# A change to a kernel

A Trainium2 kernel in Tile. Each change is traced through the code before it is run; then its result is given, and at the end why.

## The inputs

The reference program's inputs, by name, type and shape:

~~~text
L0_attn_x: float32 [16, 256, 128]
L0_attn_Wq: float32 [128, 128]
L0_attn_bq: float32 [128]
L0_attn_Wk: float32 [128, 32]
L0_attn_bk: float32 [32]
L0_attn_Wv: float32 [128, 32]
L0_attn_bv: float32 [32]
L0_attn_Wo: float32 [128, 128]
L0_attn_bo: float32 [128]
L0_attn_g1: float32 [128]
L0_attn_b1: float32 [128]
L0_attn_Wf1: float32 [128, 512]
L0_attn_bf1: float32 [512]
L0_attn_Wf2: float32 [512, 128]
L0_attn_bf2: float32 [128]
L0_attn_g2: float32 [128]
L0_attn_b2: float32 [128]
L0_ffn_gate_w: float32 [8, 128]
L0_ffn_w1: float32 [8, 448, 128]
L0_ffn_w2: float32 [8, 128, 448]
L0_ffn_w3: float32 [8, 448, 128]
~~~

## The kernel

This version passes the check below. Parts that the changes do not touch are left out, as marked.

~~~python
from contextlib import ExitStack
import numpy as np
import concourse.bass as bass
import concourse.tile as tile
from concourse import mybir
from concourse._compat import with_exitstack
from concourse.bass import ts
from concourse.masks import make_identity
F32 = mybir.dt.float32
BF16 = mybir.dt.bfloat16
F16 = mybir.dt.float16
I32 = mybir.dt.int32
AF = mybir.ActivationFunctionType
ALU = mybir.AluOpType
AX = mybir.AxisListType
B, T, D = 16, 256, 128
H, KVH, HD = 16, 4, 8
GRP = H // KVH
WIN = 32
DFF = 512
E, F = 8, 448
EPS = 1e-5
JITTER2 = 0.02
NEG = -(2.0**100)
BELOW_ALL = -3e38
P = 128
R = 2
NB = B // R
BT = R * T // P
RQ = 4
NQ = B // RQ
QB = RQ // R
NU = 2
UT = NB // NU * BT
SB = T // WIN
GD = KVH * HD
KEYS = 2 * WIN
NFC = 4
FT = F - 3 * P
NDF = DFF // P
NTOK = B * T
TT = NTOK // P
TOP = 2
NSLOT = TOP * TT + E - 1
SG = 4
NW_BUF = 3
WCH = 4
ROW = D + 2
WEXP = 2 * F + NFC * D
WQ, WK, WKS, WV = 0, 256, 288, 320
NW = 352
COLS = ["g1", "b1", "g2", "b2"]
def _packs(*groups):
    out = []
    for g in groups:
        parts, c0 = {}, 0
        for name, *shape in g:
            parts[name] = (c0, shape)
            c0 += int(np.prod(shape))
        out.append({"parts": parts, "width": c0})
    return out
PACKS = _packs(
# ... lines 63 to 71 left out
def attn_moe_kernel(ctx: ExitStack, tc: tile.TileContext, a: dict, out: bass.AP):
    nc = tc.nc
    const = ctx.enter_context(tc.tile_pool(name="const", bufs=1))
    sb = ctx.enter_context(tc.tile_pool(name="sb", bufs=2))
    sm = ctx.enter_context(tc.tile_pool(name="sm", bufs=3))
    dram = ctx.enter_context(tc.tile_pool(name="dram", bufs=1, space=bass.MemoryType.DRAM))
    pa = ctx.enter_context(tc.tile_pool(name="pa", bufs=5, space=bass.MemoryType.PSUM))
    ph = ctx.enter_context(tc.tile_pool(name="ph", bufs=2, space=bass.MemoryType.PSUM))
    py = ctx.enter_context(tc.tile_pool(name="py", bufs=1, space=bass.MemoryType.PSUM))
    def bc(ap, axis, n):
        shape = list(ap.shape)
        shape.insert(axis, n)
        return ap.unsqueeze(axis).to_broadcast(shape)
    def bank(name):
        return pa.tile([P, 512], F32, tag="pa", name=name)
    def quarter(r):
        return slice(32 * r, 32 * r + 32)
# ... lines 89 to 91 left out
    def pack(k, where, tag=None):
        t = where.tile(
            [P, PACKS[k]["width"]], F32, tag=tag or f"pack{k}", name=f"pack{k}", bufs=1
        )
        nc.sync.dma_start(t, a[f"pack{k}"])
        for name, (c0, shape) in PACKS[k]["parts"].items():
            v = t[:, c0 : c0 + int(np.prod(shape))]
            if len(shape) == 2:
                v = v.rearrange("p (a b) -> p a b", b=shape[1])
            packs[name] = v
    xs = [sb.tile([P, BT, D], F32, tag="x", name=f"x_{n}", bufs=NB) for n in range(NB)]
# ... lines 103 to 109 left out
    gate, cols, first, lower = (packs[k] for k in ("gate", "cols", "first", "lower"))
    tile_start, keep, spare = (packs[k] for k in ("tile_start", "keep", "spare"))
    numbers = packs["numbers"]
    wall, cosk, sink = (packs[k] for k in ("wall", "cosk", "sink"))
# ... lines 114 to 116 left out
    ident = const.tile([P, P], F32, tag="ident", name="ident")
    make_identity(nc, ident)
    ones = const.tile([P, P], F32, tag="ones", name="ones")
    nc.vector.memset(ones, 1.0)
    eps = const.tile([P, 2], F32, tag="eps", name="eps")
    nc.vector.memset(eps[:, 0:1], EPS)
    nc.vector.memset(eps[:, 1:2], EPS * EPS)
    power = const.tile([P, QB * BT], F32, tag="power", name="power")
    nc.vector.memset(power, -0.5)
    def col(name):
        k = COLS.index(name)
        return cols[:, k : k + 1]
    table = dram.tile([NTOK, ROW], F32, tag="table", name="table")
# ... lines 130 to 132 left out
    def after(i, last, why):
        tc.add_manual_dep(
            i.ins, last.ins.name,
            mybir.DependencyInfo(mybir.DependencyClass.Sync, mybir.DependencyReason.DATA),
            reason=why,
        )
    def add(*some):
        for i in some:
            for last in adds[-1]:
                after(i, last, "they may share rows")
        adds.append(some)
    def stats(src, n, name):
        st = sm.tile([P, n, 6], F32, tag=f"ln_st{n}", name=f"st_{name}", bufs=1)
        mv = sm.tile([P, n, 2], F32, tag=f"ln_mv{n}", name=f"mv_{name}")
        for t in range(n):
            nc.vector.bn_stats(st[:, t, :], src(t))
        for t in range(n):
            nc.vector.bn_aggr(mv[:, t, :], st[:, t, :])
        return mv
    def small(n, tag, name):
        return sm.tile([P, n], F32, tag=f"ln_{tag}{n}", name=f"{tag}_{name}")
    sg = const.tile([P, TT], F32, tag="sg", name="sg")
    counts = const.tile([P, NU, E], F32, tag="counts", name="counts")
    hots = const.tile([P, TOP, TT, E], F32, tag="hots", name="hots")
    places = const.tile([P, TT, E], F32, tag="places", name="places")
    number_of = const.tile([P, TT], F16, tag="number_of", name="number_of")
# ... lines 159 to 161 left out
    def tokens(n):
        return lambda t: xs[n][:, t, :]
    def moments(u):
        n = UT
        st = sm.tile([P, n, 6], F32, tag="st_all", name=f"st_{u}", bufs=2)
# ... lines 167 to 170 left out
        m2 = sm.tile([P, n], F32, tag="m2", name=f"m2_{u}", bufs=2)
        dv = sm.tile([P, 2, n], F32, tag="dv", name=f"dv_{u}", bufs=2)
# ... lines 173 to 177 left out
        roots = sm.tile([P, 2, n], F32, tag="roots", name=f"roots_{u}", bufs=2)
# ... lines 179 to 182 left out
        r = const.tile([P, 2, n], F32, tag=f"r{u}", name=f"r_{u}")
        nc.vector.reciprocal(r, roots)
        sh = const.tile([P, 2, n], F32, tag=f"sh{u}", name=f"sh_{u}")
# ... lines 186 to 188 left out
        nc.vector.tensor_tensor(sg[:, ts(u, n)], roots[:, 1], r[:, 0], ALU.mult)
    def norm_on(eng, dst, src, scale, shift):
        if eng is nc.scalar:
            nc.scalar.activation(dst, src, AF.Identity, bias=shift, scale=scale)
        else:
            eng.tensor_scalar(dst, src, scale, shift, ALU.mult, ALU.add)
    def rows_in(u, some, eng):
        r, sh = norm[u]
        if u not in xns:
            xns[u] = sb.tile([P, UT, ROW], F32, tag="xn", name=f"xn_{u}", bufs=NU)
        for t in some:
            norm_on(
                eng, xns[u][:, t, 0:D], xs[(u * UT + t) // BT][:, t % BT, :],
                r[:, 0, t : t + 1], sh[:, 0, t : t + 1],
            )
    def turn(n, engines):
        u, k = divmod(n, NB // NU)
        r, sh = norm[u]
        rows = sb.tile([P, BT, D], F32, tag="rows", name=f"rows_n{n}", bufs=4)
# ... lines 208 to 216 left out
        nT[n] = sb.tile([P, BT * P], F32, tag="nT", name=f"nT_{n}", bufs=NB)
# ... lines 218 to 222 left out
    def by_token(u):
        g = sb.tile([P, BT * P], F32, tag="gT", name=f"g_{u}", bufs=5)
        nc.scalar.copy(g, routed[u])
        pg = ph.tile([P, BT, NB // NU, 32], F32, tag="ph", name=f"pg_{u}")
        for t in range(BT):
            nc.tensor.transpose(pg[:, t].rearrange("p k e -> p (k e)"), g[:, ts(t, P)], ident)
        routed[u] = pg
    def tmp(shape, tag, name, dt=F32):
        return sm.tile([P, *shape], dt, tag=f"r_{tag}", name=f"{tag}_{name}", bufs=NU)
    def route(u):
        pg = routed.pop(u)
        s, dif, ex, fac = (
            v[:, k] for v in (
                sb.tile([P, 2, TOP, UT, E], F32, tag="pT", name=f"{name}_{u}", bufs=8)
# ... lines 237 to 239 left out
        few = sb.tile([P, 4, UT * E], F32, tag="pT", name=f"few_{u}", bufs=8)
# ... lines 241 to 272 left out
        pp = ph.tile([P, 2, E * UT], F32, tag="ph", name=f"pplace_{u}")
# ... lines 274 to 296 left out
        big = sb.tile([P, TOP, UT, E], F32, tag="rope", name=f"big_{u}", bufs=3)
# ... lines 298 to 309 left out
        at = const.tile([P, 2, TOP, UT], F16, tag=f"at{u}", name=f"at_{u}")
# ... lines 311 to 335 left out
    own = const.tile([P, NSLOT], I32, tag="own", name="own")
    fresh = const.tile([P, NSLOT], I32, tag="fresh", name="fresh")
    first_of = const.tile([P, NSLOT], F32, tag="first_of", name="first_of")
    token = const.tile([P, NSLOT], I32, tag="token", name="token")
    row = const.tile([P, NSLOT], I32, tag="row", name="row")
    lane = {}
    ramp = sb.tile([P, P, UT], F16, tag="kb", name="ramp", bufs=1)
    def in_lanes(u):
        for c in range(TOP):
            tag = (("qb", "vb"), ("oT", "x2"))[u][c]
            lane[u, c] = v = sb.tile([P, P, UT], F16, tag=tag, name=f"lane_{u}_{c}", bufs=1)
            nc.vector.tensor_tensor(v, ramp, bc(found_at[u][:, 1, c], 1, P), ALU.is_equal)
    def slots():
# ... lines 349 to 364 left out
        for u in range(NU):
            big = sb.tile([P, TOP, UT, E], F32, tag="rope", name=f"base_{u}", bufs=3)
# ... lines 367 to 376 left out
        found = py.tile([P, TOP, NSLOT], F32, tag="py", name="found")
        for c in range(TOP):
            for u in range(NU):
                v = sb.tile([P, NSLOT, UT], F16, tag="gT", name=f"tile_{u}_{c}", bufs=5)
# ... lines 381 to 391 left out
        past = sb.tile([P, NSLOT, E], F32, tag="gT", name="past", bufs=5)
# ... lines 393 to 400 left out
    def tokens_of(found):
        sum_f = tmp([NSLOT], "sum_f", 0)
        nc.vector.tensor_copy(sum_f, found[:, 1])
        nc.vector.tensor_tensor(sum_f, found[:, 0], sum_f, ALU.add)
        nc.vector.scalar_tensor_tensor(token, sum_f, 0.0, sum_f, ALU.is_gt, ALU.subtract)
        nc.vector.tensor_scalar(token, token, NTOK - 1, None, ALU.bitwise_and)
        empty = tmp([NSLOT], "empty", 0)
        nc.vector.scalar_tensor_tensor(empty, sum_f, 0.0, spare, ALU.is_equal, ALU.mult)
        nc.vector.tensor_tensor(row, token, empty, ALU.add)
        nc.vector.tensor_scalar(first_of, found[:, 0], 0.0, None, ALU.not_equal)
    def number(src, high, why):
        return nc.values_load(
            src, engines=[mybir.EngineType.SP], min_val=0, max_val=high,
            skip_runtime_bounds_check_because=why,
        )
    class Experts:
        def __init__(self):
            self.group, self.w, self.xT, self.th, self.it, self.ready = {}, {}, {}, {}, {}, []
            self.p, self.wt = {}, {}
            self.its = [
                const.tile([P, NFC, P], F32, tag=f"it{k}", name=f"it_{k}") for k in range(2)
            ]
            self.ws = [
                const.tile([P, WEXP], F32, tag=f"wexp{k}", name=f"w_{k}") for k in range(NW_BUF)
            ]
            for it in self.its:
                nc.vector.memset(it[FT:P, 3], 0.0)
        def fetch(self, j):
# ... lines 429 to 431 left out
            if c == 0:
                self.group[g] = sb.tile([P, SG, ROW], F32, tag="slx", name=f"slx_{g}", bufs=3)
# ... lines 434 to 441 left out
        def notes(self, g):
            s = self.group[g]
            n = min(SG, NSLOT - g * SG)
            wt = sm.tile([P, SG], F32, tag="wt", name=f"wt_{g}")
            nc.vector.tensor_tensor(
                wt[:, 0:n], first_of[:, g * SG : g * SG + n], s[:, 0:n, D + 1], ALU.mult
            )
            nc.vector.tensor_tensor(wt[:, 0:n], wt[:, 0:n], s[:, 0:n, D], ALU.add)
            self.wt[g] = wt
# ... lines 451 to 463 left out
        def rows(self, j):
            self.px = py.tile([P, P], F32, tag="py", name=f"pxs_{j}")
            nc.tensor.transpose(self.px, self.group[j // SG][:, j % SG, 0:D], ident)
        def rows_copy(self, j):
            self.xT[j] = xT = sb.tile([P, P], F32, tag="slxT", name=f"slxT_{j}", bufs=3)
            nc.scalar.copy(xT, self.px)
        def chunks(self, name):
            return ph.tile([P, NFC, P], F32, tag="ph", name=name)
        def up(self, j, k):
            n = NFC - k
            if k == 0:
                self.p[j, 0] = self.chunks(f"p_{j}")
            for c in range(n):
                nc.tensor.matmul(
                    self.p[j, k][:, c, :], lhsT=self.w[j][:, ts(NFC * k + c, P)], rhs=self.xT[j],
                    start=True, stop=True,
                )
        def gate(self, j):
            p = self.p.pop((j, 0))
            self.th[j] = th = sb.tile([P, NFC, P], F32, tag="th", name=f"th_{j}")
            nc.scalar.activation(th, p, AF.Tanh, scale=0.5)
            nc.vector.scalar_tensor_tensor(th, th, 1.0, p, ALU.add, ALU.mult)
            self.it[j] = it = self.its[j % len(self.its)]
            nc.vector.tensor_tensor(it[0:FT, 3], p[FT:P, 3], th[0:FT, 3], ALU.mult)
        def gated(self, j):
            nc.vector.tensor_tensor(
                self.it[j][:, 0:3], self.p.pop((j, 1))[:, 0:3], self.th.pop(j)[:, 0:3], ALU.mult
            )
        def down(self, j):
            self.p[j + 1, 1] = p = self.chunks(f"y_{j}")
            if j < 0:
                return
            w, it = self.w.pop(j), self.it.pop(j)
            for c in range(NFC):
                nc.tensor.matmul(
                    p[:, 3], lhsT=it[:, c, :], rhs=w[:, 2 * F + c * D : 2 * F + (c + 1) * D],
                    start=(c == 0), stop=(c == NFC - 1),
                )
        def scaled(self, j):
            if j < 0:
                return
            y = sb.tile([P, D], F32, tag="sly", name=f"sly_{j}", bufs=7)
            c0 = j % SG
            nc.scalar.mul(y, self.p[j + 1, 1][:, 3], self.wt[j // SG][:, c0 : c0 + 1])
            self.ready.append((j, y))
        def send(self):
            if not self.ready:
# ... lines 511 to 521 left out
        def begin(self):
            self.fetched = []
            self.weights(0)
            for j in range(2 * SG):
                self.fetch(j)
            for j in range(1, NW_BUF):
                self.weights(j)
        def first_half(self, j):
            self.fetch(j + 2 * SG)
            self.send()
            self.up(j, 0)
            if j + 2 < NSLOT:
                self.rows(j + 2)
        def after_first(self, j):
            self.gate(j)
            if j + 2 < NSLOT:
                self.rows_copy(j + 2)
            if j % SG == 0 and j > 0:
                self.notes(j // SG)
        def second_half(self, j):
            self.down(j - 1)
            self.up(j, 1)
            if 0 < j and j - 1 + NW_BUF < NSLOT:
                self.weights(j - 1 + NW_BUF)
        def after_second(self, j):
            self.scaled(j - 1)
            self.gated(j)
    wallg = const.tile([P, NW], F32, tag="wallg", name="wallg")
    bias = const.tile([P, 11], F32, tag="bias", name="bias")
    bo2 = const.tile([P, D], F32, tag="bo2", name="bo2")
    wf1g = const.tile([P, DFF], F32, tag="wf1g", name="wf1g")
    bf1g = const.tile([P, NDF], F32, tag="bf1g", name="bf1g")
    ohb = const.tile([P, P], BF16, tag="ohb", name="ohb")
    mkb = const.tile([P, 6 * P], BF16, tag="mkb", name="mkb")
    def fold():
        nc.vector.tensor_scalar(wallg, wall, col("g1"), None, ALU.mult)
        nc.vector.tensor_copy(ohb, packs["oh"])
        nc.vector.tensor_copy(mkb, packs["mk"])
        yield
        pb = bank("pbias")
        for k in range(10):
            for r in range(RQ):
# ... lines 564 to 570 left out
        yield
        nc.vector.tensor_tensor(bias[:, 0:10], pb[:, 0:10], qbias[:, 0:10], ALU.add)
        nc.vector.tensor_tensor(bias[0:GD, 10:11], pb[0:GD, 10:11], qbias[0:GD, 10:11], ALU.add)
        yield
        bvr = sb.tile([GD, P], F32, tag="hT", name="bvr", bufs=1)
        nc.vector.tensor_scalar(bvr, ones[0:GD, :], bias[0:GD, 10:11], None, ALU.mult)
        nc.vector.tensor_scalar(wf1g, wf1, col("g2"), None, ALU.mult)
        yield
        po = bank("pbo")
        for j in range(GRP):
            nc.tensor.matmul(
                po[:, 0:D], lhsT=bvr, rhs=wo[0:GD, j, :], start=(j == 0), stop=(j == GRP - 1)
            )
        pf = bank("pbf")
        for c in range(NDF):
            nc.tensor.matmul(
                pf[:, c : c + 1], lhsT=wf1[:, ts(c, P)], rhs=col("b2"), start=True, stop=True
            )
        yield
        nc.vector.tensor_tensor(bo2, po[:, 0:D], bo, ALU.add)
        nc.vector.tensor_tensor(bf1g, pf[:, 0:NDF], bf1, ALU.add)
    def weave(*parts):
        parts = list(parts)
        while parts:
            for g in list(parts):
                if next(g, True):
                    parts.remove(g)
    class Task:
        def __init__(self, eng, cost, write, after, lag, key):
            self.eng, self.cost, self.write, self.key = eng, cost, write, key
            self.after = [(t, lag if t.eng != eng else 0) for t in after]
            self.opened, self.at, self.kind = [], None, None
    class Plan:
        def __init__(self, **sizes):
            self.sizes, self.rings = sizes, {k: [] for k in sizes}
            self.tasks, self.slot, self.key, self.scale = [], 0, 0.0, 1.0
            self.left = {"PE": 0.0, "DVE": 0.0, "ACT": 0.0, "POOL": 0.0}
            self.gelu, self.exps = False, 0
        def add(self, eng, cost, write, after=(), lag=1, opens=(), kind=None):
            t = Task(eng, cost, write, after, lag, self.key)
            t.kind = kind
            t.opened = [(ring, []) for ring in opens]
            if eng in ("PE", "DVE"):
                self.key += cost * self.scale
            self.tasks.append(t)
            return t
        def start(self, key, scale):
            self.key, self.scale = key, scale
        def room(self, t):
            want = {}
            for ring, _ in t.opened:
                k = len(self.rings[ring]) + want.get(ring, 0) - self.sizes[ring]
                want[ring] = want.get(ring, 0) + 1
                if k >= len(self.rings[ring]):
                    return False
                if k >= 0 and any(r.at is None for r in self.rings[ring][k]):
                    return False
            return True
        def ready(self, t):
            if t.kind == "scores" and self.gelu or t.kind == "first" and self.exps:
                return False
            return self.room(t) and all(
                d.at is not None and d.at + lag <= self.slot for d, lag in t.after
            )
        def write(self, t):
            t.write()
            t.at = self.slot
            self.left[t.eng] -= t.cost
            for ring, readers in t.opened:
                self.rings[ring].append(readers)
            if t.kind in ("first", "last"):
                self.gelu = t.kind == "first"
            self.exps += {"scores": RQ, "exp": -1}.get(t.kind, 0)
            self.tasks.remove(t)
        def run(self, eng, more):
            self.left[eng] = min(self.left[eng], 0.0) + more
            while self.left[eng] > 0.0:
                t = next((t for t in self.tasks if t.eng == eng and self.ready(t)), None)
                if t is None:
                    return
                self.write(t)
        def half(self, follow=None, **more):
            self.tasks.sort(key=lambda t: t.key)
            for eng in ("ACT", "DVE", "POOL"):
                self.run(eng, more[eng])
            if follow:
                follow()
            self.run("PE", more["PE"])
            self.slot += 1
    def do(f, *args):
        return lambda: f(*args)
    def read(t, k, by):
        t.opened[k][1].append(by)
    class Quad:
        def __init__(self, q):
            self.q = q
            self.pr, self.pT, self.ps, self.po, self.mx = {}, {}, {}, {}, {}
            self.normed, self.pt, self.hT, self.gT, self.pf = {}, {}, {}, {}, {}
        def seq(self, r):
            return nT[QB * self.q + r // R][:, ts(r % R, T)]
        def project(self, to, w0):
            for r in range(RQ):
                nc.tensor.matmul(
                    to[quarter(r)], lhsT=wallg[:, w0 : w0 + GD], rhs=self.seq(r),
                    start=True, stop=True,
                )
        def keys_values(self):
            self.pk, self.pv = bank(f"pk_{self.q}"), bank(f"pv_{self.q}")
            self.project(self.pk[:, 0:T], WK)
            self.project(self.pk[:, T : 2 * T], WKS)
            self.project(self.pv[:, 0:T], WV)
        def turn_by(self, plain, swapped, k, name):
            c = sb.tile([P, T], F32, tag="rope", name=f"c{name}", bufs=3)
            nc.vector.scalar_tensor_tensor(c, plain, bias[:, k : k + 1], cosk, ALU.add, ALU.mult)
            s = sb.tile([P, T], F32, tag="rope", name=f"s{name}", bufs=3)
            nc.vector.scalar_tensor_tensor(
                s, swapped, bias[:, k + 1 : k + 2], sink, ALU.add, ALU.mult
            )
            return c, s
        def keys(self):
            c, s = self.turn_by(self.pk[:, 0:T], self.pk[:, T : 2 * T], 2 * GRP, f"k_{self.q}")
            self.k = sb.tile([P, T], F32, tag="k", name=f"k_{self.q}", bufs=1)
            nc.vector.tensor_tensor(self.k, c, s, ALU.add)
        def spread(self, name):
            v, m = (self.k, 0) if name == "kb" else (self.pv[:, 0:T], KVH)
            to = sb.tile([P, SB, KVH, WIN], F32, tag=name, name=f"{name}_{self.q}", bufs=1)
            for g in range(KVH):
                nc.scalar.mul(
                    to[:, :, g, :], v.rearrange("p (i k) -> p i k", k=WIN),
                    kmask[:, m + g : m + g + 1],
                )
            setattr(self, name, to)
        def query_products(self, j2):
            self.pq = bank(f"pq_{self.q}_{j2}"), bank(f"pqs_{self.q}_{j2}")
            for jj in range(2):
                for k in range(2):
                    self.project(self.pq[k][:, ts(jj, T)], WQ + GD * (4 * j2 + 2 * jj + k))
        def queries(self, j2):
            if j2 == 0:
                self.qb = sb.tile([P, SB, GRP, WIN], F32, tag="qb", name=f"qb_{self.q}", bufs=1)
            for jj in range(2):
                j = 2 * j2 + jj
                c, s = self.turn_by(*(v[:, ts(jj, T)] for v in self.pq), 2 * j, f"q_{self.q}_{j}")
                nc.vector.tensor_tensor(
                    self.qb[:, :, j, :], *(v.rearrange("p (i q) -> p i q", q=WIN) for v in (c, s)),
                    ALU.add,
                )
        def turned_values(self):
            self.pvt = [bank(f"pvt_{self.q}_{h}") for h in range(2)]
            for i in range(SB):
                nc.tensor.transpose(
                    self.pvt[i // 4][:, ts(i % 4, P)], self.vd[:, i].rearrange("p g k -> p (g k)"),
                    ident,
                )
        def values_by_key(self):
            self.vb = sb.tile([P, SB, P], F32, tag="vb", name=f"vb_{self.q}", bufs=1)
            for h, pt in enumerate(self.pvt):
                nc.scalar.copy(self.vb[:, 4 * h : 4 * h + 4], pt.rearrange("p (i c) -> p i c", c=P))
        def scores(self, i2):
            ps = [bank(f"ps_{self.q}_{i2}_{r}") for r in range(RQ)]
            for r in range(RQ):
                nc.tensor.matmul(
                    ps[r], lhsT=ohb[quarter(r), :],
                    rhs=mkb[quarter(r), 256 * (i2 > 0) :][:, 0:512], start=True, stop=False,
                )
            for s in range(2):
                i = 2 * i2 + s
                c0 = 0 if i else P
                for r in range(RQ):
                    nc.tensor.matmul(
                        ps[r][:, 2 * P * s + c0 : 2 * P * (s + 1)],
                        lhsT=self.qb[quarter(r), i].rearrange("p j q -> p (j q)"),
                        rhs=self.kb[quarter(r), max(i - 1, 0) : i + 1].rearrange(
                            "p c g k -> p (c g k)"
                        ),
                        start=False, stop=(s == 1),
                    )
            for r in range(RQ):
                self.ps[r, i2] = ps[r].rearrange("p (s c g k) -> p s c g k", s=2, c=2, g=KVH)
        def tops(self, i2, r):
            v = self.ps[r, i2]
            self.mx[r, i2] = mx = sm.tile(
                [P, 2, KVH], F32, tag="mx", name=f"mx_{self.q}_{i2}_{r}", bufs=12
            )
            nc.vector.tensor_reduce(
                mx, v.rearrange("p s c g k -> p s g c k"), AX.XY, ALU.max, negate=True
            )
        def weights_tile(self, i2, r):
            self.pr[r, i2] = v = sb.tile(
                [P, 2, 2, KVH, WIN], F32, tag="pr", name=f"pr_{self.q}_{r}_{i2}", bufs=8
            )
            return v
        def less_top(self, i2, r):
            self.tops(i2, r)
            v, mx, to = self.ps.pop((r, i2)), self.mx.pop((r, i2)), self.weights_tile(i2, r)
            for s in range(2):
                nc.vector.tensor_tensor(to[:, s], v[:, s], bc(bc(mx[:, s], 1, 2), 3, WIN), ALU.add)
        def exp(self, i2, r):
            if (r, i2) in self.pr:
                v = self.pr[r, i2]
                nc.scalar.activation(v, v, AF.Exp)
                return
            v, mx, to = self.ps.pop((r, i2)), self.mx.pop((r, i2)), self.weights_tile(i2, r)
            for s in range(2):
                c0 = 0 if i2 + s else 1
                for g in range(KVH):
                    nc.scalar.activation(
                        to[:, s, c0:, g], v[:, s, c0:, g], AF.Exp, bias=mx[:, s, g : g + 1]
                    )
        def turned(self, i2, r):
            k0 = 0 if i2 else 1
            pp = bank(f"ppt_{self.q}_{r}_{i2}")
            v = self.pr.pop((r, i2))
            for k in range(k0, 4):
                nc.tensor.transpose(
                    pp[:, ts(k, P)], v[:, k // 2, k % 2].rearrange("p g k -> p (g k)"), ident
                )
            self.pT[r, i2] = pp
        def turned_copy(self, i2, r):
            k0 = 0 if i2 else 1
            t = sb.tile([P, 4, P], F32, tag="pT", name=f"pT_{self.q}_{r}_{i2}", bufs=8)
            nc.scalar.copy(
                t[:, k0:], self.pT[r, i2][:, P * k0 :].rearrange("p (k q) -> p k q", q=P)
            )
            self.pT[r, i2] = t
        def values(self, i2):
            self.po[i2] = po = bank(f"po_{self.q}_{i2}")
            todo = [(s, c) for s in range(2) for c in (1, 0) if 2 * i2 + s - 1 + c >= 0]
            for z in range(2):
                for k, (s, c) in enumerate(todo):
                    for r in range(RQ):
                        nc.tensor.matmul(
                            po[quarter(r), ts(2 * z + s, P)],
                            lhsT=gones if z else self.vb[:, 2 * i2 + s - 1 + c, quarter(r)],
                            rhs=self.pT[r, i2][:, 2 * s + c, :],
                            start=(k == 0 and not z), stop=(k == len(todo) - 1 and z == 1),
                        )
        def over_sums(self, i2):
            if i2 == 0:
                self.oT = sb.tile([P, GRP, T], F32, tag="oT", name=f"oT_{self.q}", bufs=1)
            rz = sb.tile([P, 2 * P], F32, tag="rope", name=f"rz_{self.q}_{i2}", bufs=3)
            nc.vector.reciprocal(rz, self.po[i2][:, 2 * P : 4 * P])
            nc.vector.tensor_tensor(
                self.oT[:, :, ts(i2, 2 * WIN)].rearrange("p j (i q) -> p i j q", q=WIN),
                *(
                    v.rearrange("p (i j q) -> p i j q", j=GRP, q=WIN)
                    for v in (self.po.pop(i2)[:, 0 : 2 * P], rz)
                ),
                ALU.mult,
            )
        def out_products(self):
            self.px = px = [bank(f"px_{self.q}_{r}") for r in range(RQ)]
            for h in range(2):
                for j in range(GRP):
                    for r in range(RQ):
                        nc.tensor.matmul(
                            px[r][:, ts(h, D)], lhsT=self.oT[quarter(r), j, ts(h, P)],
                            rhs=wo[quarter(r), j, :], start=(h == 0 and j == 0),
                            stop=(h == 1 and j == GRP - 1),
                        )
        def normed_in(self, n):
            t0 = BT * (n % (NB // NU))
            return xns[n * NU // NB][:, t0 : t0 + BT, 0:D]
        def residual(self, b):
            n = QB * self.q + b
            if b == 0:
                self.x2 = sb.tile([P, QB * BT, D], F32, tag="x2", name=f"x2_{self.q}", bufs=1)
            for r in range(R):
                c = slice(BT * b + 2 * r, BT * b + 2 * r + 2)
                nc.vector.tensor_tensor(
                    self.x2[:, c], self.px[R * b + r][:, 0 : 2 * D].rearrange("p (c d) -> p c d", d=D),
                    self.normed_in(n)[:, 2 * r : 2 * r + 2], ALU.add,
                )
        def moments(self):
            mv = stats(lambda t: self.x2[:, t, :], QB * BT, f"c{self.q}")
            self.ve = small(QB * BT, "ve", self.q)
            nc.vector.tensor_scalar(self.ve, mv[:, :, 1], EPS, None, ALU.add)
            self.mean = mv[:, :, 0]
        def root(self):
            self.rs = small(QB * BT, "rs", self.q)
            nc.gpsimd.tensor_tensor(self.rs, self.ve, power, ALU.pow)
        def shift(self):
            self.sh = small(QB * BT, "shc", self.q)
            nc.vector.scalar_tensor_tensor(self.sh, self.mean, -1.0, self.rs, ALU.mult, ALU.mult)
        def rows(self, b, eng, some):
            if eng is nc.scalar:
                self.normed[b] = sb.tile([P, BT, D], F32, tag="rows", name=f"f{self.q}_{b}", bufs=4)
            for t in some:
                c = BT * b + t
                norm_on(
                    eng, self.normed[b][:, t, :], self.x2[:, c, :], self.rs[:, c : c + 1],
                    self.sh[:, c : c + 1],
                )
        def turned_rows(self, b):
            self.pt[b] = bank(f"pt_f{self.q}_{b}")
            for t in range(BT):
                nc.tensor.transpose(self.pt[b][:, ts(t, P)], self.normed[b][:, t, :], ident)
        def rows_copy(self, b):
            self.hT[b] = sb.tile([P, BT * P], F32, tag="hT", name=f"hT_{self.q}_{b}", bufs=1)
            nc.scalar.copy(self.hT[b], self.pt[b])
        def hidden(self, b, c):
            self.gT[b, c] = pf = bank(f"pf_{self.q}_{b}_{c}")
            nc.tensor.matmul(pf, lhsT=wf1g[:, ts(c, P)], rhs=self.hT[b], start=True, stop=True)
        def gelu(self, b, c):
            t = sb.tile([P, 512], F32, tag="gT", name=f"gT_{self.q}_{b}_{c}", bufs=5)
            nc.scalar.activation(t, self.gT[b, c], AF.Gelu, bias=bf1g[:, c : c + 1])
            self.gT[b, c] = t
        def ffn_products(self, b, t):
            if t == 0:
                self.pf[b] = bank(f"pff_{self.q}_{b}")
            for c in range(NDF):
                nc.tensor.matmul(
                    self.pf[b][:, ts(t, D)], lhsT=self.gT[b, c][:, ts(t, P)], rhs=wf2[:, c, :],
                    start=(c == 0), stop=(c == NDF - 1),
                )
        def ffn_added(self, b):
            x = xs[QB * self.q + b]
            nc.vector.tensor_tensor(x, self.pf[b].rearrange("p (c d) -> p c d", d=D), x, ALU.add)
        def core(self, add, ahead):
            pk = add("PE", 1.3, self.keys_values, ahead, lag=0, opens=("pa", "pa", "k", "kb", "vd"))
            vd = add("ACT", 1.7, do(self.spread, "vd"), [pk])
            kr = add("DVE", 1.2, self.keys, [pk])
            kb = add("ACT", 1.7, do(self.spread, "kb"), [kr])
            qs = []
            for j2 in range(GRP // 2):
                pq = add(
                    "PE", 1.75, do(self.query_products, j2), qs, lag=0,
                    opens=("pa", "pa") if j2 else ("pa", "pa", "qb"),
                )
                first_ = pq if j2 == 0 else first_
                qs = [add("DVE", 2.4, do(self.queries, j2), [pq])]
                read(pq, 0, qs[0])
                read(pq, 1, qs[0])
            vt = add("PE", 0.9, self.turned_values, [vd], opens=("pa", "pa", "vb"))
            vb = add("ACT", 1.2, self.values_by_key, [vt])
            for k, t in enumerate((kr, vd, kb)):
                read(pk, k, t)
            read(pk, 4, vt)
            read(vt, 0, vb)
            read(vt, 1, vb)
            done = []
            for i2 in range(SB // 2):
                ps = add("PE", 1.1, do(self.scores, i2), [kb, *qs], opens=("pa",) * RQ, kind="scores")
                tops = []
                for r in range(RQ):
                    tops.append(
                        add("DVE", 0.72, do(self.tops, i2, r), [ps]) if r < 2
                        else add("DVE", 1.55, do(self.less_top, i2, r), [ps], opens=("pr",))
                    )
                turns_ = []
                for r in range(RQ):
                    ex = add(
                        "ACT", 0.65 if r >= 2 else 1.5, do(self.exp, i2, r), [tops[r]],
                        opens=() if r >= 2 else ("pr",), kind="exp",
                    )
                    read(ps, r, tops[r] if r >= 2 else ex)
                    t = add("PE", 0.44, do(self.turned, i2, r), [ex], opens=("pa", "pT"))
                    read(tops[r] if r >= 2 else ex, 0, t)
                    turns_.append((t, add("ACT", 0.6, do(self.turned_copy, i2, r), [t])))
                    read(t, 0, turns_[-1][1])
                po = add("PE", 1.9, do(self.values, i2), [vb, *(c for _, c in turns_)],
                         opens=("pa",) if i2 else ("pa", "oT"))
                for t, _ in turns_:
                    read(t, 1, po)
                on = add("DVE", 0.9, do(self.over_sums, i2), [po])
                read(po, 0, on)
                self.heads = po if i2 == 0 else self.heads
                done.append(on)
            read(pk, 3, ps)
            read(first_, 2, ps)
            read(vt, 2, po)
            self.last_scores = ps
            self.done = done
        def ffn(self, add, biased):
            blocks = range(QB)
            xb = [
                add("POOL", 1.3, do(self.biased_in, b), biased) for b in blocks
            ]
            px = add("PE", 1.2, self.out_products, self.done, opens=("pa",) * RQ + ("x2",))
            read(self.heads, 1, px)
            x2 = [
                add("DVE", 0.85, do(self.residual, b), [px, xb[b]])
                for b in blocks
            ]
            for r in range(RQ):
                read(px, r, x2[r // R])
            keep = [add("POOL", 1.3, do(self.residual_out, b), [x2[b]], lag=2) for b in blocks]
            plan.start(self.q + 1.8, 1 / 28)
            mo = add("DVE", 3.6, self.moments, x2)
            root = add("POOL", 1.7, self.root, [mo], lag=2)
            sh = add("DVE", 0.35, self.shift, [root], lag=3)
            ges = []
            for b in blocks:
                ra = add("ACT", 0.9, do(self.rows, b, nc.scalar, (0, 2)), [sh], opens=("rows",))
                rd = add("DVE", 0.8, do(self.rows, b, nc.vector, (1, 3)), [ra], lag=0)
                pt = add("PE", 0.44, do(self.turned_rows, b), [ra, rd], opens=("pa", "hT"))
                read(ra, 0, pt)
                ht = add("ACT", 0.6, do(self.rows_copy, b), [pt])
                read(pt, 0, ht)
                for t in (ra, rd):
                    read(px, RQ, t)
                behind, hidden, ges = ges[-1:], [], []
                for c in range(NDF):
                    f = add("PE", 0.87, do(self.hidden, b, c), [ht], opens=("pa", "gT"))
                    g = add(
                        "ACT", 2.0 if c == 0 else 0.7, do(self.gelu, b, c),
                        [f, *(ges[-1:] or behind)], kind={0: "first", NDF - 1: "last"}.get(c),
                    )
                    read(f, 0, g)
                    read(pt, 1, f)
                    hidden.append(f)
                    ges.append(g)
                prev = []
                for t in range(BT):
                    g = add(
                        "PE", 0.9, do(self.ffn_products, b, t), [*ges, *prev],
                        opens=() if t else ("pa",),
                    )
                    prev = [g]
                    first_ = g if t == 0 else first_
                for f in hidden:
                    read(f, 1, g)
                fa = add("DVE", 0.75, do(self.ffn_added, b), [g, keep[b]])
                read(first_, 0, fa)
            add("POOL", 3.0, self.finish, [fa], lag=2)
            read(px, RQ, keep[-1])
        def biased_in(self, b):
            xn = self.normed_in(QB * self.q + b)
            nc.gpsimd.tensor_tensor(xn, xn, bc(bo2, 1, BT), ALU.add)
        def residual_out(self, b):
            x = xs[QB * self.q + b]
            nc.gpsimd.tensor_tensor(x, x, self.x2[:, ts(b, BT), :], ALU.add)
        def finish(self):
            blocks = range(QB * self.q, QB * self.q + QB)
            add(*(nc.gpsimd.dma_start(out=out_blk[n], in_=xs[n], accum_op=ALU.add) for n in blocks))
    BUSY = 48
    PLENTY = dict(ACT=3.0, DVE=3.0, POOL=0.0, PE=3.0)
    engines = mybir.EngineType
    with tc.manual_schedule(
        engines={engines.SP, engines.Pool, engines.PE, engines.DVE, engines.Activation}
    ):
        experts = Experts()
        routes = [route(u) for u in range(NU)]
        parts = [moments(u) for u in range(NU)]
        turns = []
        folds, finding = fold(), slots()
        act, dve, pool = nc.scalar, nc.vector, nc.gpsimd
        plan = Plan(
            pa=5, pr=8, pT=8, gT=5, rows=4, k=1, kb=1, vd=1, qb=1, vb=1, oT=1, x2=1, hT=1
        )
        quads = [Quad(q) for q in range(NQ)]
        folding = []
        for q, quad in enumerate(quads):
            plan.start(q, 1 / 56)
            quad.core(plan.add, [quads[q - 1].last_scores] if q else [])
            if q == 0:
                f = plan.add("DVE", 0.8, lambda: next(folds))
                f = plan.add("PE", 2.0, lambda: next(folds), [f], opens=("pa", "pa"))
                b = plan.add("DVE", 0.5, lambda: next(folds, None), [f])
                for _, readers in f.opened:
                    readers.append(b)
                folding.append(b)
            plan.start(q + 1, 1 / 28)
            quad.ffn(plan.add, folding)
        early = [t for t in plan.tasks if t.eng == "PE"][:2]
        pool.tensor_copy(number_of, numbers)
        busy = bank("busy")
        for _ in range(BUSY):
            nc.tensor.matmul(busy[:, 0:P], lhsT=ones, rhs=ones, start=True, stop=True)
        next(parts[0])
        next(parts[0])
        next(parts[1])
        next(parts[0])
        for n in range(NB + 2):
            if n < NB:
                turns.append(
                    turn(n, (act, pool, pool, pool) if n < NB // NU else (dve, dve, pool, pool))
                )
                next(turns[n])
            if n == 1:
                next(parts[1])
                next(parts[1])
                next(parts[0], None)
                next(parts[1], None)
            if 1 <= n <= NB:
                next(turns[n - 1])
            if n >= 2:
                next(turns[n - 2], None)
            if n == NB // NU + 1:
                by_token(0)
        by_token(1)
        weave(routes[0])
        weave(routes[0])
        pool.tensor_copy(ramp, bc(packs["lanes"], 2, UT))
        next(folds)
        weave(routes[1], routes[0])
        rows_in(0, range(0, 8), act)
        weave(routes[1])
        rows_in(0, range(8, UT), act)
        rows_in(1, range(0, 8), act)
        next(folds)
        for t in early:
            plan.write(t)
        weave(routes[1], routes[0])
        weave(finding, routes[1])
        rows_in(1, range(8, UT), pool)
        in_lanes(0)
        weave(routes[0], routes[1])
        in_lanes(1)
        weave(finding)
        next(folds)
        experts.begin()
        plan.slot = 1
        for _ in range(2):
            plan.half(**PLENTY)
        experts.notes(0)
        for j in range(2):
            experts.rows(j)
            experts.rows_copy(j)
        per_half = sum(t.cost for t in plan.tasks if t.eng == "PE") / (2 * NSLOT - 24)
        for j in range(NSLOT):
            experts.first_half(j)
            plan.half(
                lambda: experts.after_first(j), ACT=2.0, DVE=1.6, POOL=0.0, PE=per_half
            )
            experts.second_half(j)
            plan.half(
                lambda: experts.after_second(j), ACT=2.0, DVE=1.6, POOL=1.5, PE=per_half
            )
        experts.down(NSLOT - 1)
        experts.scaled(NSLOT - 1)
        while experts.ready:
            experts.send()
        while plan.tasks:
            plan.half(ACT=3.0, DVE=3.0, POOL=3.0, PE=3.0)
def _shape_constants():
    dims = HD // 2
# ... lines 1108 to 1119 left out
    def by_strip(v):
        v = np.where(v, 0.0, NEG).reshape(P, 2, 1, WIN)
        return np.broadcast_to(v, (P, 2, KVH, WIN)).reshape(P, -1)
    mk = [by_strip(valid & (key >= WIN)), by_strip(valid), by_strip(valid)]
    tok = np.arange(TT)[None, :] * P + p[:, None]
    c = {
        "cosk": cos,
        "sink": sin,
        "kmask": np.concatenate([own * scale, own], axis=1),
        "gones": p[:, None] // WIN == np.arange(GD)[None, :] // HD,
        "mk": np.concatenate(mk, axis=1),
        "oh": row == np.arange(P)[None, :] % WIN,
        "first": np.broadcast_to(E - np.arange(E), (P, E)),
        "lower": np.triu(np.ones((P, P)), 1),
        "tile_start": np.broadcast_to(np.arange(NSLOT), (P, NSLOT)),
        "keep": np.broadcast_to(np.tile(np.arange(UT) > 0, E), (P, E * UT)),
# ... lines 1136 to 1140 left out
def _laid_out(i):
    def swap(w):
        return w.reshape(-1, w.shape[-1] // HD, 2, HD // 2)[:, :, ::-1].reshape(w.shape)
    def heads(w):
        both = np.stack([w, swap(w)], axis=1).reshape(-1, 2, KVH, GRP, HD)
        return both.transpose(0, 3, 1, 2, 4).reshape(-1, 2 * H * HD)
    def rows(v):
        return np.tile(v.reshape(-1, GD).T, (RQ, 1))
    i = {k.split("_", 2)[2]: np.asarray(v) for k, v in i.items()}
    bq, bk, bv = i["bq"][None], i["bk"][None], i["bv"][None]
    wo = i["Wo"].reshape(KVH, GRP, HD, D).transpose(0, 2, 1, 3).reshape(GD, GRP, D)
    return {
        "x": i["x"],
# ... lines 1154 to 1161 left out
        "wo": np.tile(wo, (P // GD, 1, 1)),
# ... lines 1163 to 1177 left out
def kernel(**inputs):
# ... lines 1179 to 1183 left out
    named = {**_laid_out(inputs), **_shape_constants()}
    for k, g in enumerate(PACKS):
        named[f"pack{k}"] = np.concatenate(
            [np.asarray(named.pop(n), np.float32).reshape(P, -1) for n in g["parts"]], axis=1
        )
    for name, v in named.items():
        v = np.ascontiguousarray(v)
        arrays[f"in_{name}_dram"] = v
        args[name] = nc.dram_tensor(
            f"in_{name}_dram", v.shape, mybir.dt.from_np(v.dtype), kind="ExternalInput"
        ).ap()
    out = nc.dram_tensor("out_0_dram", (NTOK + P, D), F32, kind="ExternalOutput").ap()
# ... lines 1196 to 1200 left out
~~~

## The check

Each version is built for the chip and then run in the instruction-level simulator with its race detector on. The run must end, and the outputs must be finite and agree with the reference within bounds. A version can fail by a data race, a semaphore race, a deadlock, NaN or inf, wrong values, a read of memory that it has not written, or a refusal by the build. The simulator fills memory that was never written with NaN and refuses most reads of bytes that still belong to an earlier tile. Tile gives a tile its slot at its first write; tiles of one tag take their slots in the order in which the code first writes them, while other ready work may be reordered; a deadlock over slots is found when the kernel is built.

## Change 1, to the kernel above

~~~diff
--- before.py
+++ after.py
@@ -666,6 +666,7 @@
             self.q = q
             self.pr, self.pT, self.ps, self.po, self.mx = {}, {}, {}, {}, {}
             self.normed, self.pt, self.hT, self.gT, self.pf = {}, {}, {}, {}, {}
+            self.cq = {}
         def seq(self, r):
             return nT[QB * self.q + r // R][:, ts(r % R, T)]
         def project(self, to, w0):
@@ -674,12 +675,31 @@
                     to[quarter(r)], lhsT=wallg[:, w0 : w0 + GD], rhs=self.seq(r),
                     start=True, stop=True,
                 )
-        def keys_values(self):
-            self.pk, self.pv = bank(f"pk_{self.q}"), bank(f"pv_{self.q}")
+        def key_products(self):
+            self.pk = bank(f"pk_{self.q}")
             self.project(self.pk[:, 0:T], WK)
             self.project(self.pk[:, T : 2 * T], WKS)
+        def value_products(self):
+            self.pv = bank(f"pv_{self.q}")
             self.project(self.pv[:, 0:T], WV)
+        def copied(self, plain, swapped, k):
+            tag, n = ("cq", 5) if self.q else ("pr", 8)
+            c = sb.tile([P, 2, T], F32, tag=tag, name=f"c{self.q}_{k}", bufs=n)
+            for n, v in enumerate((plain, swapped)):
+                nc.scalar.activation(c[:, n], v, AF.Identity, bias=bias[:, k + n : k + n + 1])
+            return c[:, 0], c[:, 1]
+        def keys_copied(self):
+            self.ck = self.copied(self.pk[:, 0:T], self.pk[:, T : 2 * T], 2 * GRP)
+        def queries_copied(self, j2):
+            self.cq[j2] = [
+                self.copied(*(v[:, ts(jj, T)] for v in self.pq), 2 * (2 * j2 + jj))
+                for jj in range(2)
+            ]
         def turn_by(self, plain, swapped, k, name):
+            if self.q < AHEAD:
+                for v, by in ((plain, cosk), (swapped, sink)):
+                    nc.vector.tensor_tensor(v, v, by, ALU.mult)
+                return plain, swapped
             c = sb.tile([P, T], F32, tag="rope", name=f"c{name}", bufs=3)
             nc.vector.scalar_tensor_tensor(c, plain, bias[:, k : k + 1], cosk, ALU.add, ALU.mult)
             s = sb.tile([P, T], F32, tag="rope", name=f"s{name}", bufs=3)
@@ -688,7 +708,8 @@
             )
             return c, s
         def keys(self):
-            c, s = self.turn_by(self.pk[:, 0:T], self.pk[:, T : 2 * T], 2 * GRP, f"k_{self.q}")
+            v = self.ck if self.q < AHEAD else (self.pk[:, 0:T], self.pk[:, T : 2 * T])
+            c, s = self.turn_by(*v, 2 * GRP, f"k_{self.q}")
             self.k = sb.tile([P, T], F32, tag="k", name=f"k_{self.q}", bufs=1)
             nc.vector.tensor_tensor(self.k, c, s, ALU.add)
         def spread(self, name):
@@ -710,7 +731,8 @@
                 self.qb = sb.tile([P, SB, GRP, WIN], F32, tag="qb", name=f"qb_{self.q}", bufs=1)
             for jj in range(2):
                 j = 2 * j2 + jj
-                c, s = self.turn_by(*(v[:, ts(jj, T)] for v in self.pq), 2 * j, f"q_{self.q}_{j}")
+                v = [v[:, ts(jj, T)] for v in self.pq] if self.q >= AHEAD else self.cq[j2][jj]
+                c, s = self.turn_by(*v, 2 * j, f"q_{self.q}_{j}")
                 nc.vector.tensor_tensor(
                     self.qb[:, :, j, :], *(v.rearrange("p (i q) -> p i q", q=WIN) for v in (c, s)),
                     ALU.add,
@@ -887,25 +909,33 @@
             x = xs[QB * self.q + b]
             nc.vector.tensor_tensor(x, self.pf[b].rearrange("p (c d) -> p c d", d=D), x, ALU.add)
         def core(self, add, ahead):
-            pk = add("PE", 1.3, self.keys_values, ahead, lag=0, opens=("pa", "pa", "k", "kb", "vd"))
-            vd = add("ACT", 1.7, do(self.spread, "vd"), [pk])
-            kr = add("DVE", 1.2, self.keys, [pk])
+            soon = self.q < AHEAD
+            first = [] if soon else ahead
+            pk = add("PE", 0.9, self.key_products, first, lag=0, opens=("pa",))
+            pv = add("PE", 0.45, self.value_products, first, lag=0, opens=("pa", "vd"))
+            vd = add("ACT", 1.7, do(self.spread, "vd"), [pv])
+            kc = add("ACT", 0.9, self.keys_copied, [pk]) if soon else pk
+            kr = add("DVE", 1.2, self.keys, [kc], opens=("k", "kb"))
+            read(pk, 0, kc if soon else kr)
             kb = add("ACT", 1.7, do(self.spread, "kb"), [kr])
-            qs = []
+            qs, pqs = [], []
             for j2 in range(GRP // 2):
-                pq = add(
-                    "PE", 1.75, do(self.query_products, j2), qs, lag=0,
-                    opens=("pa", "pa") if j2 else ("pa", "pa", "qb"),
-                )
-                first_ = pq if j2 == 0 else first_
-                qs = [add("DVE", 2.4, do(self.queries, j2), [pq])]
-                read(pq, 0, qs[0])
-                read(pq, 1, qs[0])
+                pq = add("PE", 1.75, do(self.query_products, j2), [*first, *qs[-1:]], lag=0, opens=("pa", "pa"))
+                qc = add("ACT", 1.8, do(self.queries_copied, j2), [pq]) if soon else pq
+                qs.append(add(
+                    "DVE", 2.4, do(self.queries, j2), [qc, *qs], opens=() if j2 else ("qb",)
+                ))
+                pqs += [pq, qc]
+                for n in range(2):
+                    read(pq, n, qc if soon else qs[-1])
             vt = add("PE", 0.9, self.turned_values, [vd], opens=("pa", "pa", "vb"))
             vb = add("ACT", 1.2, self.values_by_key, [vt])
-            for k, t in enumerate((kr, vd, kb)):
-                read(pk, k, t)
-            read(pk, 4, vt)
+            self.early = [pk, kc, *pqs] if soon else []
+            if self.q == 0:
+                self.early = [pk, pv, vd, *self.early[1:], vt, vb]
+            read(pv, 0, vd)
+            read(pv, 1, vt)
+            read(kr, 0, kb)
             read(vt, 0, vb)
             read(vt, 1, vb)
             done = []
@@ -936,8 +966,8 @@
                 read(po, 0, on)
                 self.heads = po if i2 == 0 else self.heads
                 done.append(on)
-            read(pk, 3, ps)
-            read(first_, 2, ps)
+            read(kr, 1, ps)
+            read(qs[0], 0, ps)
             read(vt, 2, po)
             self.last_scores = ps
             self.done = done
@@ -1003,7 +1033,7 @@
         def finish(self):
             blocks = range(QB * self.q, QB * self.q + QB)
             add(*(nc.gpsimd.dma_start(out=out_blk[n], in_=xs[n], accum_op=ALU.add) for n in blocks))
-    BUSY = 48
+    BUSY, AHEAD = 48, 2
     PLENTY = dict(ACT=3.0, DVE=3.0, POOL=0.0, PE=3.0)
     engines = mybir.EngineType
     with tc.manual_schedule(
@@ -1032,7 +1062,6 @@
                 folding.append(b)
             plan.start(q + 1, 1 / 28)
             quad.ffn(plan.add, folding)
-        early = [t for t in plan.tasks if t.eng == "PE"][:2]
         pool.tensor_copy(number_of, numbers)
         busy = bank("busy")
         for _ in range(BUSY):
@@ -1063,14 +1092,16 @@
         weave(routes[0])
         pool.tensor_copy(ramp, bc(packs["lanes"], 2, UT))
         next(folds)
+        next(folds)
         weave(routes[1], routes[0])
         rows_in(0, range(0, 8), act)
         weave(routes[1])
+        next(folds)
         rows_in(0, range(8, UT), act)
         rows_in(1, range(0, 8), act)
-        next(folds)
-        for t in early:
-            plan.write(t)
+        for quad in quads:
+            for t in quad.early:
+                plan.write(t)
         weave(routes[1], routes[0])
         weave(finding, routes[1])
         rows_in(1, range(8, UT), pool)
@@ -1078,9 +1109,8 @@
         weave(routes[0], routes[1])
         in_lanes(1)
         weave(finding)
-        next(folds)
         experts.begin()
-        plan.slot = 1
+        plan.slot, plan.left = 1, dict.fromkeys(plan.left, 0.0)
         for _ in range(2):
             plan.half(**PLENTY)
         experts.notes(0)
~~~

### Trace

1. The diff, hunk by hunk.
 - `__init__`: adds dict `cq`.
 - `keys_values` is split into `key_products` (bank `pk`) and `value_products` (bank `pv`).
 - `copied`, `keys_copied` and `queries_copied`: ScalarE evacuates PSUM with bias into `[P, 2, T]` fp32 tiles, tag `pr` (8) for quad 0 and `cq` (5) for quad 1.
 - `turn_by`, `keys`, `queries`: for `q < 2`, VectorE multiplies those copies in place by `cosk` and `sink`.
 - `core`: new tasks, moved ring openings (`k`, `kb`, `qb`, `vd`), and a list `self.early`.
 - `AHEAD = 2`; the old `early` list of two PE tasks goes.
 - Main program: `next(folds)` moves earlier; every quad's `early` tasks are written before `in_lanes`; `plan.left` is reset.

2. Constants. NB = 16/2 = 8, BT = 2·256/128 = 4, NQ = 4, QB = 2, UT = 16, SB = 8, TT = 32, NSLOT = 64 + 7 = 71. A `copied` tile is 2·256·4 = 2048 B, and a `pr` tile is 2·2·4·32·4 = 2048 B, so the sizes match.

3. Is `bias` ready before `copied` reads it? Fold segments run 1 (`wallg`), 2 (`pbias` matmuls), 3 (`bias`). The new code calls `next(folds)` twice after `ramp` and once more after `weave(routes[1])`, all before the early loop. `copied` reads columns 8, 9 for keys and up to 7 for queries, written by `nc.vector.tensor_tensor(bias[:, 0:10], ...)`. The number of `next(folds)` calls in the main program stays three, so the three plan tasks still get segments 4, 5 and 6. Some lines of `fold` are left out, but its yields between these statements are printed. Nothing is missing here.

4. Arithmetic. Old: (plain + bias)·cosk, (swapped + bias)·sink. New: ScalarE gives v·1 + bias[k+n], then VectorE multiplies by `cosk` for `plain` and `sink` for `swapped`. The `n` reused as loop variable is read for `bufs=n` before the loop rebinds it. In place with identical input and output patterns, both inputs SBUF: legal. PSUM is read by ScalarE, which is allowed. The values are the same.

5. Does `self.pq` get overwritten by j2 = 1 before j2 = 0 is used? For early quads the order is pq0, qc0, pq1, qc1, and `queries` takes `self.cq[j2][jj]`. For quads 2 and 3, `pq` of j2 = 1 depends on `qs[-1:]`, as before. Closed by `else self.cq[j2][jj]`.

6. PSUM banks in the early loop, five `pa` slots. Quad 0: pk, pv, then pq (2), four banks. ScalarE reads `pv` in `vd` and `pk` in `kc` before the next pair is written in code order. pq1's two banks take the remaining slot and pv's freed one; `vt`'s two need pk's and the first pq bank's, read by `kc` and `qc0`. Quad 1 repeats this with readers earlier in the code. No cycle there.

7. Does `pr` break Plan's ring of 8, which does not count quad 0's five copies? The copies are tag indices 0 to 4, and attention tile j is index j + 5. Counted in rotation, as Plan counts, index j + 5 comes 8 after index j − 3, which is attention tile j − 8 once j ≥ 8; tiles 3 to 7 come 8 after the copies, whose readers `keys` and `queries` precede the scores. Consistent.

8. Which other tags do the early tasks open? With q == 0: `self.early = [pk, pv, vd, *self.early[1:], vt, vb]`, so the list is pk, pv, vd, kc, pq0, qc0, pq1, qc1, vt, vb. `vd` uses tag `vd`, shown only in `spread`. But the last task runs `values_by_key`: `self.vb = sb.tile([P, SB, P], F32, tag="vb", ..., bufs=1)` with `nc.scalar.copy(self.vb[...])`. So `vb_0` gets the only `vb` slot in the early loop. Who else uses `vb`?

9. `in_lanes(u)`: `tag = (("qb", "vb"), ("oT", "x2"))[u][c]`, `bufs=1`. For u = 0, c = 1 the tag is `vb`, in the same pool `sb`. It is 128·16·2 = 4096 B, and `vb_0` is 8·128·4 = 4096 B: one shared slot. `in_lanes(0)` is called after the early loop, so `lane_0_1` is second in the tag's order and needs `vb_0` released.

10. When is `vb_0` released? Its readers are the matmuls of `values(i2)`, `lhsT=gones if z else self.vb[:, ...]`, for i2 = 0 to 3. Those tasks are not in `early`; they are issued only through `plan.half`, after `experts.begin()`. In the old code `vb_0` was also written through `plan.half`, after the lanes had been used; the old `early` held only `keys_values` and the first `query_products`, neither opening `vb` in memory.

11. Can `values(0)` run without `lane_0_1`? It needs `pT`, hence `exp`, hence `scores`, hence `qb_0` from `queries` on VectorE. Those VectorE instructions are written after `in_lanes(0)`, and the block is a `tc.manual_schedule` covering DVE, so they stand behind `nc.vector.tensor_tensor(v, ramp, ...)` for `lane_0_1`. That instruction waits for `values(3)` on PE. `values(3)` waits, through `scores`, for `queries`. The cycle: lane write → `values` → `scores` → `queries` → behind the lane write.

12. Could other ordering undo it? `kb_0` also needs the `kb` slot that `ramp` holds, and `ramp` is read by the `lane_0_1` write and by the lanes of u = 1. So `kb_0`, needed by `scores`, cannot get its slot before `lane_0_1` is written, whatever the VectorE queue order. This second path closes the cycle by slots alone. `slots` is partly left out, but nothing in it can release `vb_0`, whose readers are in `values`.

13. Remaining places. `qb_0` is first written in `queries`, after `lane_0_0`, so that tag keeps its order; `oT` and `x2` likewise. `cq` adds 5·2048 = 10 KiB; the packs and left-out tiles prevent a total, so an overflow is neither shown nor excluded. Resetting `plan.left` changes only pacing.

14. Weighing. Steps 8 to 12 give a certain slot cycle on `vb`, independent of data and timing. A space refusal is only possible. The forecast is a deadlock over slots, to be found when the kernel is built: `lane_0_1` waits for `vb_0`, whose readers wait for tiles behind `lane_0_1`.

Verdict before the run: it deadlocks (chance of passing: 4 in 100).

### Result

The version deadlocked.

~~~text
DeadlockException: Deadlock detected!
Tile lane_0_1_704 (needed by I-705, InstTensorTensor from kernel.py::347) is waiting for a slot of tag 'vb' of pool 'sb' (bufs=1); all of that tag's slots are held by vb_0_588.
If the tiles on a line above must be live at the same time, raise bufs= for their tag or give some of them another tag.
  line 1226, in kernel: with _tile.TileContext(nc) as tc:
~~~

## Trying a fix

Steps 8 to 12 found this. `lane_0_1` waits for the one `vb` slot, held by `vb_0`, which quad 0's `early` list writes before `in_lanes(0)`. A repair has to write `vb_0` after the lanes; its two PSUM banks must not stay open meanwhile, so `vt` leaves with it.

~~~diff
--- before.py
+++ after.py
@@ -933,5 +933,5 @@
             self.early = [pk, kc, *pqs] if soon else []
             if self.q == 0:
-                self.early = [pk, pv, vd, *self.early[1:], vt, vb]
+                self.early = [pk, pv, vd, *self.early[1:]]
             read(pv, 0, vd)
             read(pv, 1, vt)
~~~

`vt` and `vb` of quad 0 now run through `plan.half`, after both `in_lanes` calls, so `lane_0_1` comes first in tag `vb`, as before the change. All early `pa` banks still get their ScalarE readers. `vd_0` stays early; quad 1's `early` list writes no `vd` tile, so tag `vd` is not blocked. The main risk is that the 10 KiB of `cq` overflows SBUF, followed by a left-out user of `pr`. A pass is more likely than not. Chance of passing: 77 in 100.

The patched version passed the check.

The run confirms that the lanes and `vb_0` can share the `vb` slot in this order, and that `cq` fits; the patched version was not run on a chip. The patch cures the fault and gives up only the early `vt` and `vb` of quad 0. Writing `vb_0` after the lanes is one repair, not the only possible kind: "A repair has to" is too strict, since the message itself also names more `bufs` or another tag. The words "its two PSUM banks must not stay open meanwhile" are unproven: no run kept `vt` early without `vb`. No other printed place needs mending.

## Why change 1 failed

The deciding rule comes from the statement of the check: tiles of one tag share its slots and take them in the order in which the code first writes them. A tile with `bufs=1` therefore has to be done with before the next tile of its tag is written.

In the first kernel, `early` held only the first two PE tasks, `keys_values` and one `query_products`, so `vb_0` came after the lanes in tag `vb`.

On a chip. The build stops while the instructions are being ordered, so no program exists and nothing reaches a chip.

The trace in hindsight. Steps 8 to 12 hold, and steps 8 to 11 alone decide it. Step 12 adds a second path through `ramp`, which the message does not mention but the code supports.

Step 6 is false where it says "Quad 1 repeats this": quad 0 opens 1 + 1 + 2 + 2 + 2 = 8 banks in the loop, while quad 1's list holds neither `pv` nor `vt` and opens 1 + 2 + 2 = 5. Nothing in the verdict hung on it.

Step 13 left space open because of left-out tiles. The patched version keeps the `cq` tag and passed, so that doubt is settled for this check. The use of `pr` in step 7 also stayed as it was and raised no fault.

To carry over. When a change writes a task earlier, list every tag that task's tiles use and find who else borrows that tag between the old and new places. Check that no tile whose slot the borrower waits for has a reader that depends on the borrower; with `bufs=1` that is the moved tile itself.
